# A change to a kernel

A Trainium2 kernel in raw Bass. Each change is traced through the code before it is run; then its result is given, and at the end why.

## The inputs

From the reference program:

~~~python
kernel_name = 'mk_gnn_preln_d2_gnn_r64_6a6c5a'
~~~

The reference program's inputs, by name, type and shape:

~~~text
x: float32 [100000, 48]
src: int32 [25000]
dst: int32 [25000]
edge_attr_40: float32 [25000, 40]
edge_type_8: int32 [25000]
edge_weight: float32 [25000]
edge_weight1: float32 [25000, 1]
node_type_119: int32 [100000]
node_vec: float32 [100000]
L0_gnn_W1: float32 [48, 40]
L0_gnn_b1: float32 [48]
L0_gnn_W2: float32 [48, 48]
L0_gnn_b2: float32 [48]
L0_gnn_emb: float32 [119, 32]
L0_gnn_adaptW: float32 [32, 32]
L0_gnn_gamma: float32 [48]
L0_gnn_beta: float32 [48]
L1_gnn_weight1: float32 [8, 48, 48]
L1_gnn_weight2: float32 [8, 48, 48]
L1_gnn_bias1: float32 [48]
L1_gnn_bias2: float32 [48]
~~~

## The kernel

This version passes the check below. Parts that the changes do not touch are left out, as marked.

~~~python
from contextlib import ExitStack
import concourse.bass as bass
from concourse import mybir
import numpy as np
F32 = mybir.dt.float32
I32 = mybir.dt.int32
ALU = mybir.AluOpType
ACT = mybir.ActivationFunctionType
CONSTS = 13 * 16
AX_X = mybir.AxisListType.X
P = 128
N = 100000
E = 25000
H = 48
RAD = 40
NREL = 8
NTYPE = 119
GEMB = 32
CUTOFF = 6.0
EPS = 1e-5
TILES = 4
BE = TILES * P
NBLOCK = -(-E // BE)
NR = 16
NP = NBLOCK * P * NR
NULL = N
DUMP = NP - 2 * P
assert NULL < DUMP and NP >= N
TW = H + 2
AW = H + 1
G1 = 2 * TILES + NR
G2 = TILES + NR
KW = (G2 + TILES) * H
CW1 = NREL * H
KC = CW1 // P
OFF = -1.0e30
ADDS = 16 * TILES
HALF = 64
SLOTS = 4
ROUNDS = NBLOCK // SLOTS
LOOPS = NBLOCK // 2
assert NBLOCK == 2 * LOOPS + 1 == SLOTS * ROUNDS + 1 and CW1 == KC * P
def build(nc, table, edge_idx, edge_rows, edge_feat, dist, norm, rel, w1t, b1, w2b, embt, adaptt,
          gamma, beta, rw1, rb1, rw2, rb2, out):
    agg0 = nc.dram_tensor("agg0", [NP, AW], F32).ap()
    agg1 = nc.dram_tensor("agg1", [NP, H], F32).ap()
    kept = nc.dram_tensor("kept", [NBLOCK, P, KW], F32).ap()
    x_mid = nc.dram_tensor("x_mid", [NBLOCK, P, NR * H], F32).ap()
    table_chunks = table.rearrange("(c p r) w -> c p (r w)", p=P, r=NR)
    agg0_chunks = agg0.rearrange("(c p r) w -> c p (r w)", p=P, r=NR)
    agg1_chunks = agg1.rearrange("(c p r) w -> c p (r w)", p=P, r=NR)
    out_chunks = out.rearrange("(c p r) w -> c p (r w)", p=P, r=NR)
    with ExitStack() as ctx:
        def sb(name, shape, dt=F32):
            return ctx.enter_context(nc.sbuf_tensor(name, shape, dt))
        def sem(name):
            return ctx.enter_context(nc.semaphore(name))
        def pair_of(make, name, *args):
            return [make(f"{name}_{s}", *args) for s in range(2)]
        def slots_of(make, name, *args):
            return [make(f"{name}_{s}", *args) for s in range(SLOTS)]
        ident = sb("ident", [P, P])
        iota_type = sb("iota_type", [P, NTYPE])
        iota_rel = sb("iota_rel", [P, NREL])
        earlier = sb("earlier", [P, 2 * P])
        dump_id = sb("dump_id", [P, TILES // 2, 2])
        zeros = sb("zeros", [P, NR * AW])
        bias_rows = sb("bias_rows", [P, NR, H])
        half_pi = sb("half_pi", [P, 1])
        eps = sb("eps", [P, 1])
        w1t_sb = sb("w1t_sb", [RAD, H])
        b1_sb = sb("b1_sb", [P, 1])
        w2b_sb = sb("w2b_sb", [P, H])
        embt_sb = sb("embt_sb", [GEMB, NTYPE])
        adaptt_sb = sb("adaptt_sb", [GEMB, GEMB])
        ada = sb("ada", [GEMB, NTYPE])
        q_sb = sb("q_sb", [NTYPE, NTYPE])
        gamma_b = sb("gamma_b", [P, H])
        beta_b = sb("beta_b", [P, H])
        rb2_b = sb("rb2_b", [P, H])
        rw1_sb = sb("rw1_sb", [H + NREL, CW1])
        rw2_sb = sb("rw2_sb", [P, KC, HALF])
        dist_sb = sb("dist_sb", [P, NBLOCK * TILES])
        cw_a = sb("cw_a", [P, NBLOCK * TILES])
        cw_b = sb("cw_b", [P, NBLOCK * TILES])
        cw_all = sb("cw_all", [P, NBLOCK * TILES])
        idx = pair_of(sb, "idx", [P, 2 * TILES], I32)
        rows = pair_of(sb, "rows", [P, BE], I32)
        feat = pair_of(sb, "feat", [RAD, BE])
        nodes = pair_of(sb, "nodes", [P, G1, TW])
        once = pair_of(sb, "once", [P, TILES], I32)
        kept_out = pair_of(sb, "kept_out", [P, G2 + TILES, H])
        sums = pair_of(sb, "sums", [P, TILES, AW])
        stats = sb("stats", [P, G1, 6])
        mean2 = sb("mean2", [P, G1])
# ... lines 96 to 125 left out
        chunk_x = pair_of(sb, "chunk_x", [P, NR, TW])
        norm_all = sb("norm_all", [P, NBLOCK * TILES])
        rel_all = sb("rel_all", [P, NBLOCK * TILES], I32)
        dkey = pair_of(sb, "dkey", [P, TILES], I32)
        once1 = pair_of(sb, "once1", [P, TILES], I32)
# ... lines 131 to 152 left out
        ygam = sb("ygam", [P, G2, H])
        h2 = sb("h2", [P, TILES, H + NREL])
        h2n = sb("h2n", [P, TILES, H])
        h2_t = sb("h2_t", [H + NREL, BE])
        hid1 = sb("hid1", [P, KC, BE])
        msg1_t = sb("msg1_t", [P, BE // 2])
# ... lines 159 to 163 left out
        def psum(name, shape):
            return ctx.enter_context(nc.psum_tensor(name, shape, F32))
# ... lines 166 to 171 left out
        consts_in = sem("consts_in")
        rw1_in = sem("rw1_in")
        rb1_in = sem("rb1_in")
        agg0_set = sem("agg0_set")
        agg1_set = sem("agg1_set")
        idx_in = pair_of(sem, "idx_in")
# ... lines 178 to 193 left out
        S = {n: sem(n) for n in names1 + names2}
# ... lines 195 to 199 left out
        adds0_done = sem("adds0_done")
        adds1_done = sem("adds1_done")
        added1 = pair_of(sem, "added1")
        x_stored = pair_of(sem, "x_stored")
        last_in = slots_of(sem, "last_in")
        out_done = sem("out_done")
        x_beta_done = sem("x_beta_done")
        out_stored = slots_of(sem, "out_stored")
        pool_set = sem("pool_set")
        vec_set = sem("vec_set")
        act_set = sem("act_set")
        pe_set = sem("pe_set")
        sp_steps = sem("sp_steps")
        pool_steps = sem("pool_steps")
        act_steps = sem("act_steps")
        pe_steps = sem("pe_steps")
        def hold(eng, steps, semaphore, value):
            eng.wait_ge(semaphore, value)
            eng.sem_inc(steps, 1)
        def ready(b):
            return b + 3
        def free1(b):
            return b + 2
        def free2(b):
            return b + 1
        def run(eng, block_body):
            with eng.Fori(0, ROUNDS) as i:
                for s in range(SLOTS):
                    block_body(i, s)
            block_body(ROUNDS, 0)
        def skewed(eng, turn):
            turn(0, 0, True, False, False, False)
            turn(0, 1, True, True, False, False)
            turn(1, 0, True, True, True, False)
            turn(1, 1, True, True, True, True)
            with eng.Fori(2, LOOPS) as i:
                turn(i, 0, True, True, True, True)
                turn(i, 1, True, True, True, True)
            turn(LOOPS, 0, True, True, True, True)
            turn(LOOPS, 1, False, True, True, True)
            turn(LOOPS + 1, 0, False, False, True, True)
            turn(LOOPS + 1, 1, False, False, False, True)
        def place(t):
            return (t % 2) * 2 + t // 2
        ps_hidden = [ps_h, ps_k[1]]
        def gate_rows(t):
            return (ps_m, ps_k[0])[t // 2][:, t % 2 * H:(t % 2 + 1) * H]
        blk = ctx.enter_context(nc.Block())
        @blk.sync
        def _(sp):
            def bc(a, n):
                return a.rearrange("(o n) -> o n", o=1).to_broadcast([P, n])
            def flat(a):
                return a.rearrange("o p w -> (o p) w")
            def stage1_early(i, s):
                b = i * 2 + s
                hold(sp, sp_steps, S["h1_done"], free2(b))
                sp.dma_start(feat[s][:, :], edge_feat[bass.ds(b, 1)].rearrange("o f e -> (o f) e")).then_inc(feat_in[s], 16)
                hold(sp, sp_steps, S["stats_done"], free2(b))
                hold(sp, sp_steps, S["same_done"], free2(b))
                hold(sp, sp_steps, S["once_done"], free2(b))
                sp.dma_start(idx[s][:, :], flat(edge_idx[bass.ds(b, 1)])).then_inc(idx_in[s], 16)
                sp.dma_start(rows[s][:, :], edge_rows[bass.ds(b, 1), BE:2 * BE].to_broadcast([P, BE])).then_inc(rows_in[s], 16)
            def stage1_late(i, s):
                b = i * 2 + s
                hold(sp, sp_steps, S["msg_done"], free2(b))
                hold(sp, sp_steps, S["hid_done"], free2(b))
                sp.dma_start(nodes[s][:, 2 * TILES:G1, :].rearrange("p r w -> p (r w)"),
                             flat(table_chunks[bass.ds(b, 1)])).then_inc(chunk_in[s], 16)
            def stage1_store(i, s):
                b = i * 2 + s
                sp.dma_start(flat(agg1_chunks[bass.ds(b, 1)]), bias_rows[:, :, :].rearrange("p r w -> p (r w)")).then_inc(agg1_set, 16)
                hold(sp, sp_steps, S["kept_done"], ready(b))
                sp.dma_start(flat(kept[bass.ds(b, 1)]), kept_out[s][:, :, :].rearrange("p r w -> p (r w)")).then_inc(kept_stored[s], 16)
            sp.dma_start(adaptt_sb[:, :], adaptt).then_inc(consts_in, 16)
            sp.dma_start(embt_sb[:, :], embt).then_inc(consts_in, 16)
            sp.dma_start(dist_sb[:, :], dist).then_inc(consts_in, 16)
            sp.dma_start(w1t_sb[:, :], w1t).then_inc(consts_in, 16)
            for h in (0, HALF):
                sp.dma_start(b1_sb[h:h + H, :], b1.rearrange("(n o) -> n o", o=1)).then_inc(consts_in, 16)
                sp.dma_start(w2b_sb[h:h + H + 1, :], w2b).then_inc(consts_in, 16)
            sp.dma_start(gamma_b[:, :], bc(gamma, H)).then_inc(consts_in, 16)
            sp.dma_start(beta_b[:, :], bc(beta, H)).then_inc(consts_in, 16)
            sp.dma_start(rb2_b[:, :], bc(rb2, H)).then_inc(consts_in, 16)
            sp.dma_start(norm_all[:, :], norm).then_inc(consts_in, 16)
            sp.dma_start(rel_all[:, :], rel).then_inc(consts_in, 16)
            sp.wait_ge(vec_set, 3)
            for s in range(2):
                stage1_early(0, s)
                stage1_late(0, s)
            stage1_early(1, 0)
            stage1_late(1, 0)
            stage1_early(1, 1)
            stage1_store(0, 0)
            stage1_late(1, 1)
            with sp.Fori(2, LOOPS) as i:
                stage1_early(i, 0)
                stage1_store(i - 2, 1)
                stage1_late(i, 0)
                stage1_early(i, 1)
                stage1_store(i - 1, 0)
                stage1_late(i, 1)
            stage1_early(LOOPS, 0)
            stage1_store(LOOPS - 2, 1)
            stage1_late(LOOPS, 0)
            stage1_store(LOOPS - 1, 0)
            stage1_store(LOOPS - 1, 1)
            stage1_store(LOOPS, 0)
            sp.wait_ge(kept_stored[0], 16 * (LOOPS + 1))
            sp.wait_ge(kept_stored[1], 16 * LOOPS)
            sp.wait_ge(added0[0], ADDS * (LOOPS + 1))
            sp.wait_ge(added0[1], ADDS * LOOPS)
            def stage2_idx(i, s):
                b = i * 2 + s
                hold(sp, sp_steps, S["tot_done"], free2(b))
                sp.dma_start(idx[s][:, :], flat(edge_idx[bass.ds(b, 1)])).then_inc(idx2_in[s], 16)
            def stage2_rows(i, s):
                b = i * 2 + s
                hold(sp, sp_steps, S["same1_done"], free2(b))
                hold(sp, sp_steps, S["once1_done"], free2(b))
                sp.dma_start(rows[s][:, :], edge_rows[bass.ds(b, 1), 0:BE].to_broadcast([P, BE])).then_inc(rows2_in[s], 16)
                sp.dma_start(dkey[s][:, :], flat(edge_idx[bass.ds(b, 1), :, 0:TILES])).then_inc(rows2_in[s], 16)
            def stage2_chunk(i, s, first):
                b = i * 2 + s
                hold(sp, sp_steps, S["x2_done"], free2(b))
                if not first:
                    hold(sp, sp_steps, x_stored[s], i * 16)
                sp.dma_start(agg_in[s][:, TILES:G2, :].rearrange("p r w -> p (r w)"),
                             flat(agg0_chunks[bass.ds(b, 1)])).then_inc(agg_chunk_in[s], 16)
                sp.dma_start(kept_in[s][:, :, :].rearrange("p r w -> p (r w)"), flat(kept[bass.ds(b, 1)])).then_inc(kept_got[s], 16)
                sp.dma_start(chunk_x[s][:, :, :].rearrange("p r w -> p (r w)"), flat(table_chunks[bass.ds(b, 1)])).then_inc(kept_got[s], 16)
            def stage2_store(i, s):
                b = i * 2 + s
                hold(sp, sp_steps, S["x2_done"], ready(b))
                sp.dma_start(flat(x_mid[bass.ds(b, 1)]), x2[s][:, TILES:G2, :].rearrange("p r w -> p (r w)")).then_inc(x_stored[s], 16)
            for s in range(2):
                stage2_idx(0, s)
                stage2_chunk(0, s, True)
            with sp.Fori(0, LOOPS - 1) as i:
                for s in range(2):
                    stage2_idx(i + 1, s)
                    stage2_rows(i, s)
                    stage2_store(i, s)
                    stage2_chunk(i + 1, s, False)
            stage2_idx(LOOPS, 0)
            stage2_rows(LOOPS - 1, 0)
            stage2_store(LOOPS - 1, 0)
# ... lines 347 to 354 left out
            sp.wait_ge(added1[1], ADDS * LOOPS)
            def stage3_loads(i, s, first):
                b = i * SLOTS + s
                if not first:
                    hold(sp, sp_steps, out_done, b - SLOTS + 3)
                    hold(sp, sp_steps, out_stored[s], i * 16)
                sp.dma_start(agg_last[s][:, :], flat(agg1_chunks[bass.ds(b, 1)])).then_inc(last_in[s], 16)
                sp.dma_start(x_last[s][:, :], flat(x_mid[bass.ds(b, 1)])).then_inc(last_in[s], 16)
            for s in range(SLOTS):
                stage3_loads(0, s, True)
            with sp.Fori(1, ROUNDS) as i:
                for s in range(SLOTS):
                    stage3_loads(i, s, False)
            stage3_loads(ROUNDS, 0, False)
            for s in range(SLOTS):
                sp.wait_ge(out_stored[s], 16 * (ROUNDS + (s == 0)))
        @blk.gpsimd
        def _(pool):
            nc.gpsimd.memset(zeros[:, :], 0.0).then_inc(pool_set, 1)
            nc.gpsimd.memset(ident[:, :], 0.0).then_inc(pool_set, 1)
            nc.gpsimd.memset(earlier[:, :], 1.0).then_inc(pool_set, 1)
            nc.gpsimd.memset(rw1_sb[:, :], OFF).then_inc(pool_set, 1)
            nc.gpsimd.memset(gate_in[0][:, :], 1.0).then_inc(pool_set, 1)
            nc.gpsimd.memset(gate_in[1][:, :], 1.0).then_inc(pool_set, 1)
            nc.gpsimd.memset(rw2_sb[:, :, :], 0.0).then_inc(pool_set, 1)
            nc.gpsimd.memset(half_pi[:, :], float(np.pi / 2)).then_inc(pool_set, 1)
            nc.gpsimd.memset(eps[:, :], EPS).then_inc(pool_set, 1)
            nc.gpsimd.iota(iota_type[:, :], pattern=[[1, NTYPE]], base=0, channel_multiplier=0,
                           allow_small_or_imprecise_dtypes=True).then_inc(pool_set, 1)
            nc.gpsimd.iota(iota_rel[:, :], pattern=[[1, NREL]], base=0, channel_multiplier=0,
                           allow_small_or_imprecise_dtypes=True).then_inc(pool_set, 1)
            nc.gpsimd.iota(dump_id[:, :, :], pattern=[[0, TILES // 2], [P, 2]], base=DUMP, channel_multiplier=1,
                           allow_small_or_imprecise_dtypes=True).then_inc(pool_set, 1)
            pool.wait_ge(pool_set, 12)
            nc.gpsimd.affine_select(out=ident[:, :], in_=ident[:, :], compare_op=ALU.not_equal, fill=1.0, base=0,
                                    pattern=[[-1, P]], channel_multiplier=1).then_inc(pool_set, 1)
            nc.gpsimd.affine_select(out=earlier[:, P:2 * P], in_=earlier[:, P:2 * P], compare_op=ALU.is_gt, fill=0.0,
                                    base=0, pattern=[[-1, P]], channel_multiplier=1).then_inc(pool_set, 1)
            pool.sem_inc(adds0_done, 2)
            pool.sem_inc(adds1_done, 2)
            def was_added0(i, s):
                hold(pool, adds0_done, added0[s], (i + 1) * ADDS)
            def was_added1(i, s):
                hold(pool, adds1_done, added1[s], (i + 1) * ADDS)
            def gather_ends(i, s, half):
                b = i * 2 + s
                if half == 0:
                    hold(pool, pool_steps, idx_in[s], (i + 1) * 16)
                    hold(pool, pool_steps, S["hid_ends_done"], free2(b))
                    hold(pool, pool_steps, S["zdst_done"], free2(b))
                else:
                    hold(pool, pool_steps, S["msg_done"], free2(b))
                for t in range((1 - half) * TILES, (2 - half) * TILES):
                    pool.indirect_dma_start(nodes[s][:, t, :], None, table,
                                            bass.IndirectOffsetOnAxis(ap=idx[s][:, t:t + 1], axis=0)).then_inc(ends_in[s], 16)
            def add0(i, s, q):
                b = i * 2 + s
                if q == 0:
                    hold(pool, pool_steps, S["once_done"], ready(b))
                    hold(pool, pool_steps, S["sums_copied"], ready(b))
                else:
                    hold(pool, pool_steps, added0[s], i * ADDS + 32 * q)
                for t in (2 * q, 2 * q + 1):
                    pool.indirect_dma_start(agg0, bass.IndirectOffsetOnAxis(ap=once[s][:, t:t + 1], axis=0),
                                            sums[s][:, t, :], None, compute_op=ALU.add).then_inc(added0[s], 16)
            for s in range(2):
                gather_ends(0, s, 0)
                gather_ends(0, s, 1)
            gather_ends(1, 0, 0)
            pool.wait_ge(agg0_set, 16 * NBLOCK)
            add0(0, 0, 0)
            gather_ends(1, 0, 1)
            add0(0, 0, 1)
            with pool.Fori(1, LOOPS) as i:
                gather_ends(i, 1, 0)
                was_added0(i - 1, 0)
                add0(i - 1, 1, 0)
                gather_ends(i, 1, 1)
                add0(i - 1, 1, 1)
                gather_ends(i + 1, 0, 0)
                was_added0(i - 1, 1)
                add0(i, 0, 0)
                gather_ends(i + 1, 0, 1)
                add0(i, 0, 1)
            was_added0(LOOPS - 1, 0)
            add0(LOOPS - 1, 1, 0)
            add0(LOOPS - 1, 1, 1)
            was_added0(LOOPS - 1, 1)
            add0(LOOPS, 0, 0)
            add0(LOOPS, 0, 1)
            pool.wait_ge(added0[0], ADDS * (LOOPS + 1))
            def gather_agg0(i, s):
                b = i * 2 + s
                hold(pool, pool_steps, idx2_in[s], (i + 1) * 16)
                hold(pool, pool_steps, S["ydiv_done"], free2(b))
                for t in range(TILES):
                    pool.indirect_dma_start(agg_in[s][:, t, :], None, agg0,
                                            bass.IndirectOffsetOnAxis(ap=idx[s][:, TILES + t:TILES + t + 1], axis=0)).then_inc(agg_ends_in[s], 16)
            def add1(i, s):
                b = i * 2 + s
                hold(pool, pool_steps, S["once1_done"], ready(b))
                hold(pool, pool_steps, S["sums1_copied"], ready(b))
                for q in range(TILES // 2):
                    if q:
                        hold(pool, pool_steps, added1[s], i * ADDS + 32 * q)
                    for t in (2 * q, 2 * q + 1):
                        pool.indirect_dma_start(agg1, bass.IndirectOffsetOnAxis(ap=once1[s][:, t:t + 1], axis=0),
                                                sums1[s][:, t, :], None, compute_op=ALU.add).then_inc(added1[s], 16)
            for i, s in ((0, 0), (0, 1), (1, 0), (1, 1), (2, 0)):
                gather_agg0(i, s)
            pool.wait_ge(agg1_set, 16 * NBLOCK)
            gather_agg0(2, 1)
            add1(0, 0)
            gather_agg0(3, 0)
            was_added1(0, 0)
            add1(0, 1)
            with pool.Fori(2, LOOPS - 1) as i:
                gather_agg0(i + 1, 1)
                was_added1(i - 2, 1)
                add1(i - 1, 0)
                gather_agg0(i + 2, 0)
                was_added1(i - 1, 0)
                add1(i - 1, 1)
            was_added1(LOOPS - 3, 1)
            add1(LOOPS - 2, 0)
            for i, s in ((LOOPS - 2, 1), (LOOPS - 1, 0), (LOOPS - 1, 1), (LOOPS, 0)):
# ... lines 481 to 484 left out
        def _(pe):
# ... lines 486 to 491 left out
            nc.tensor.matmul(ps_q[0:NTYPE, 0:NTYPE], embt_sb[:, :], ada[:, :], start=True, stop=True).then_inc(pe_set, 1)
            pe.wait_ge(pool_set, 14)
            pe.wait_ge(vec_set, 2)
            def h1(i, s):
                b = i * 2 + s
                hold(pe, pe_steps, feat_in[s], (i + 1) * 16)
                hold(pe, pe_steps, S["gate_in_done"], free2(b))
                for h in range(2):
                    last = nc.tensor.matmul(ps_hidden[s][HALF * h:HALF * h + H, 0:BE // 2], w1t_sb[:, :],
                                            feat[s][:, h * (BE // 2):(h + 1) * (BE // 2)], start=True, stop=True)
                last.then_inc(S["h1_done"], 1)
            def sums_of_pairs(s, width, m, at):
                for q in range(TILES // 2):
                    a = 2 * q
                    nc.tensor.matmul(ps_s[:, a * width:(a + 1) * width], same_a[s][:, q, :], m[:, at(a), :], start=True, stop=False)
                    nc.tensor.matmul(ps_s[:, a * width:(a + 1) * width], same_b[s][:, q, 0:P], m[:, at(a + 1), :], start=False, stop=True)
                    last = nc.tensor.matmul(ps_s[:, (a + 1) * width:(a + 2) * width], same_b[s][:, q, P:2 * P], m[:, at(a + 1), :],
                                            start=True, stop=True)
                return last
            def stage1(i, s):
                b = i * 2 + s
                hold(pe, pe_steps, S["onehot_done"], ready(b))
                hold(pe, pe_steps, S["onehot_copied"], free1(b))
                for t in range(TILES):
                    last = nc.tensor.transpose(ps_t[0:NTYPE, t * P:(t + 1) * P], onehot[:, t, :], ident[:, :])
                last.then_inc(S["onehot_t_done"], 1)
                hold(pe, pe_steps, S["onehot_copied"], ready(b))
                hold(pe, pe_steps, S["logit_done"], free1(b))
                for t in range(TILES):
                    last = nc.tensor.matmul(ps_q[:, t * NTYPE:(t + 1) * NTYPE], onehot_t[:, t, :], q_sb[:, :], start=True, stop=True)
                last.then_inc(S["q_done"], 1)
                hold(pe, pe_steps, S["gate_in_done"], ready(b))
                hold(pe, pe_steps, S["msg_done"], free1(b))
                for t in range(TILES):
                    h = HALF * (t // 2)
                    last = nc.tensor.matmul(gate_rows(t), gate_in[s][h:h + H + 1, t % 2 * P:(t % 2 + 1) * P],
                                            w2b_sb[h:h + H + 1, :], start=True, stop=True)
                last.then_inc(S["gate_done"], 1)
                hold(pe, pe_steps, S["same_done"], ready(b))
                hold(pe, pe_steps, S["msg_done"], ready(b))
                hold(pe, pe_steps, S["sums_copied"], free1(b))
                sums_of_pairs(s, AW, msg, lambda t: t).then_inc(S["sums_done"], 1)
            h1(0, 0)
            h1(0, 1)
            with pe.Fori(0, LOOPS - 1) as i:
                stage1(i, 0)
                stage1(i, 1)
                h1(i + 1, 0)
                h1(i + 1, 1)
            stage1(LOOPS - 1, 0)
            stage1(LOOPS - 1, 1)
            h1(LOOPS, 0)
            stage1(LOOPS, 0)
            pe.wait_ge(rw1_in, 32)
            pe.wait_ge(rb1_in, 16 * NREL)
            def stage2(i, s, y, e, d, f):
                b = i * 2 + s
                if e:
                    hold(pe, pe_steps, S["rel_done"], ready(b - 1))
                    hold(pe, pe_steps, S["h2_done"], ready(b - 1))
                    hold(pe, pe_steps, S["h2t_copied"], free1(b - 1))
                    for t in range(TILES):
                        last = nc.tensor.transpose(ps_t[0:H + NREL, t * P:(t + 1) * P], h2[:, t, :], ident[:, :])
                    last.then_inc(S["h2t_done"], 1)
                if d:
                    hold(pe, pe_steps, S["m1_copied"], ready(b - 2))
                    hold(pe, pe_steps, S["msg1_done"], free1(b - 2))
                    for t in range(TILES // 2):
                        last = nc.tensor.transpose(ps_q[:, t * P:(t + 1) * P], msg1_t[:, t * P:(t + 1) * P], ident[:, :])
                    last.then_inc(S["m1t_done"], 1)
                if f:
                    hold(pe, pe_steps, S["same1_done"], ready(b - 3))
                    hold(pe, pe_steps, S["msg1_done"], ready(b - 3))
                    hold(pe, pe_steps, S["sums1_copied"], free1(b - 3))
                    sums_of_pairs(1 - s, H, msg1[1 - s], place).then_inc(S["sums1_done"], 1)
                if e:
                    hold(pe, pe_steps, S["h2t_copied"], ready(b - 1))
                    for k in range(KC):
                        hold(pe, pe_steps, S[f"relu{k}_done"], free1(b - 1))
                        nc.tensor.matmul(ps_k[k][:, :], rw1_sb[:, k * P:(k + 1) * P], h2_t[:, :],
                                         start=True, stop=True).then_inc(S[f"k{k}_done"], 1)
                if e:
                    hold(pe, pe_steps, S["m1_copied"], free1(b - 1))
                    for k in range(KC):
                        hold(pe, pe_steps, S[f"relu{k}_done"], ready(b - 1))
                        for h in range(2):
                            last = nc.tensor.matmul(ps_m[HALF * h:HALF * (h + 1), 0:BE // 2], rw2_sb[:, k, :],
                                                    hid1[:, k, h * (BE // 2):(h + 1) * (BE // 2)], start=(k == 0), stop=(k == KC - 1))
                    last.then_inc(S["m1_done"], 1)
            skewed(pe, stage2)
        @blk.scalar
        def _(act):
            for n in ("onehot_copied", "gate_in_done", "std_done", "hid_ends_done", "hid_done", "sums_copied", "ysq_done",
                      "ystd_done", "esq_done", "estd_done", "h2_done", "h2t_copied", "relu0_done", "relu1_done",
                      "relu2_done", "m1_copied", "sums1_copied"):
                act.sem_inc(S[n], 2)
            act.wait_ge(pool_set, 12)
            with act.Fori(0, NBLOCK) as c:
                act.dma_start(agg0_chunks[bass.ds(c, 1)].rearrange("o p w -> (o p) w"), zeros[:, :]).then_inc(agg0_set, 16)
            act.dma_start(rw1_sb[0:H, :], rw1).then_inc(rw1_in, 16)
            act.dma_start(rw2_sb[:, :, 0:H], rw2.rearrange("(k p) h -> p k h", p=P)).then_inc(rw1_in, 16)
            for r in range(NREL):
                act.dma_start(rw1_sb[H + r:H + r + 1, r * H:(r + 1) * H], rb1.rearrange("(o n) -> o n", o=1)).then_inc(rb1_in, 16)
            act.wait_ge(vec_set, 4)
            nc.scalar.activation(cw_b[:, :], cw_a[:, :], ACT.Sin, bias=half_pi[:, :], scale=-float(np.pi) / CUTOFF).then_inc(act_set, 1)
            def gate_hidden(i, s):
                b = i * 2 + s
                hold(act, act_steps, S["h1_done"], ready(b))
                hold(act, act_steps, S["gate_done"], free2(b))
                for h in (0, HALF):
                    last = nc.scalar.activation(gate_in[s][h:h + H, :], ps_hidden[s][h:h + H, 0:BE // 2], ACT.Silu,
                                                bias=b1_sb[h:h + H, :], scale=1.0)
                last.then_inc(S["gate_in_done"], 1)
            def turned_and_std(i, s):
                b = i * 2 + s
                hold(act, act_steps, S["onehot_t_done"], ready(b))
                hold(act, act_steps, S["q_done"], free1(b))
                nc.scalar.copy(onehot_t[:, :, :].rearrange("p t e -> p (t e)"), ps_t[0:NTYPE, :]).then_inc(S["onehot_copied"], 1)
                hold(act, act_steps, S["var_done"], ready(b))
                hold(act, act_steps, S["rstd_done"], free1(b))
                nc.scalar.activation(std[:, :], var[:, :], ACT.Sqrt, bias=eps[:, :], scale=1.0 / H).then_inc(S["std_done"], 1)
            def hidden_and_sums(i, s):
                b = i * 2 + s
                hold(act, act_steps, S["kept_done"], free2(b))
                hold(act, act_steps, S["shift_done"], ready(b))
                for r in range(G2):
                    at = r + TILES
                    row = nc.scalar.activation(hid[s][:, r, :], nodes[s][:, at, 0:H], ACT.Relu, bias=shift[s][:, at:at + 1],
                                               scale=rstd[s][:, at:at + 1], accum_out=hsum[s][:, r:r + 1])
                    if r == TILES - 1:
                        row.then_inc(S["hid_ends_done"], 1)
                row.then_inc(S["hid_done"], 1)
                hold(act, act_steps, adds0_done, free2(b))
                hold(act, act_steps, S["sums_done"], ready(b))
                nc.scalar.copy(sums[s][:, :, :].rearrange("p t w -> p (t w)"), ps_s[:, 0:TILES * AW]).then_inc(S["sums_copied"], 1)
            act.wait_ge(consts_in, CONSTS)
            turned_and_std(0, 0)
            with act.Fori(0, LOOPS) as i:
                gate_hidden(i, 0)
                gate_hidden(i, 1)
                hidden_and_sums(i, 0)
                turned_and_std(i, 1)
                hidden_and_sums(i, 1)
                turned_and_std(i + 1, 0)
            gate_hidden(LOOPS, 0)
            hidden_and_sums(LOOPS, 0)
            def stage2(i, s, y, e, d, f):
                b = i * 2 + s
                if e:
                    hold(act, act_steps, S["ecen_done"], ready(b - 1))
                    hold(act, act_steps, S["evar_done"], free1(b - 1))
                    nc.scalar.activation(sq[:, :, :], cen[:, :, :], ACT.Square).then_inc(S["esq_done"], 1)
                if y:
                    hold(act, act_steps, S["ycen_done"], ready(b))
                    hold(act, act_steps, S["yvar_done"], free1(b))
                    nc.scalar.activation(ysq[:, :, :], ycen2[:, :, :], ACT.Square).then_inc(S["ysq_done"], 1)
                if d:
# ... lines 649 to 662 left out
                if e:
# ... lines 664 to 667 left out
                    hold(act, act_steps, S["k2_done"], free1(b - 1))
                    nc.scalar.copy(h2_t[:, :], ps_t[0:H + NREL, :]).then_inc(S["h2t_copied"], 1)
                if f:
                    hold(act, act_steps, adds1_done, free2(b - 3))
# ... lines 672 to 679 left out
            def stage3(i, s):
                b = i * SLOTS + s
                hold(act, act_steps, out_done, ready(b))
                act.dma_start(out_chunks[bass.ds(b, 1)].rearrange("o p w -> (o p) w"), out_sb[s][:, :]).then_inc(out_stored[s], 16)
            run(act, stage3)
        @blk.vector
        def _(dve):
# ... lines 687 to 694 left out
            V = nc.vector
            def cols(a, n):
                return a.unsqueeze(2).to_broadcast([P, a.shape[1], n])
            def each(a, n):
                return a.unsqueeze(1).to_broadcast([P, n, a.shape[1]])
# ... lines 700 to 714 left out
            dve.wait_ge(act_set, 5)
            dve.wait_ge(pool_set, 14)
            def same_node(s, keys):
                for q in range(TILES // 2):
                    a = 2 * q
                    V.tensor_scalar(same_a[s][:, q, :], rows[s][:, a * P:(a + 1) * P], keys[:, a:a + 1], None, ALU.is_equal)
                    last = V.tensor_scalar(same_b[s][:, q, :], rows[s][:, a * P:(a + 2) * P],
                                           keys[:, a + 1:a + 2], None, ALU.is_equal)
                return last
            def count_ahead(s, keys, work, counts):
                for t in range(TILES):
                    a = t - t % 2
                    n = P * (1 + t % 2)
                    last = V.scalar_tensor_tensor(out=work[:, t, 0:n], in0=rows[s][:, a * P:a * P + n], scalar=keys[:, t:t + 1],
                                                  in1=earlier[:, 2 * P - n:2 * P], op0=ALU.is_equal, op1=ALU.mult,
                                                  accum_out=counts[:, t:t + 1])
                return last
            dump = dump_id[:, :, :].rearrange("p q a -> p (q a)")
            def keep_hidden(i, s):
                b = i * 2 + s
                dve.wait_ge(S["hid_done"], ready(b))
                V.tensor_scalar(hmean[:, :], hsum[s][:, :], -1.0 / H, None, ALU.mult).then_inc(S["hmean_done"], 1)
                dve.wait_ge(S["hmean_done"], ready(b))
                V.tensor_tensor(kept_out[s][:, 0:G2, :], hid[s][:, :, :], cols(hmean[:, :], H), ALU.add).then_inc(S["kept_done"], 1)
            def stage1(i, s, behind, first):
                b = i * 2 + s
                keys = idx[s][:, TILES:2 * TILES]
# ... lines 742 to 747 left out
                for r in range(G1):
                    last = V.bn_stats(stats[:, r, :], nodes[s][:, r, 0:H])
                last.then_inc(S["stats_done"], 1)
                dve.wait_ge(S["stats_done"], ready(b))
                def of(n):
                    return stats[:, :, n:n + 1].rearrange("p r o -> p (r o)")
# ... lines 754 to 769 left out
                node_w = nodes[s][:, 0:TILES, H:H + 1].rearrange("p t o -> p (t o)")
                V.tensor_tensor(coef[:, :], node_w, cw_all[:, bass.ds(b * TILES, TILES)], ALU.mult).then_inc(S["coef_done"], 1)
                dve.wait_ge(S["turned_done"], ready(b))
                dve.wait_ge(adds0_done, free2(b))
# ... lines 774 to 777 left out
                V.scalar_tensor_tensor(out=shift[s][:, :], in0=mean2[:, :], scalar=-0.5, in1=rstd[s][:, :], op0=ALU.mult,
                                       op1=ALU.mult).then_inc(S["shift_done"], 1)
                if not first:
                    dve.wait_ge(kept_stored[s], i * 16)
                V.tensor_tensor(kept_out[s][:, G2:G2 + TILES, :], nodes[s][:, TILES:2 * TILES, 0:H], each(beta_b[:, :], TILES), ALU.add)
                dve.wait_ge(S["shift_done"], ready(b))
                for t in range(TILES):
                    last = V.tensor_scalar(zdst[:, t, :], nodes[s][:, t, 0:H], rstd[s][:, t:t + 1], shift[s][:, t:t + 1],
                                           ALU.mult, ALU.add)
                last.then_inc(S["zdst_done"], 1)
                if behind:
                    keep_hidden(i + s - 1, 1 - s)
# ... lines 790 to 794 left out
                for t in range(TILES):
                    last = V.scalar_tensor_tensor(out=junk_q[:, t, :], in0=iota_type[:, :],
                                                  scalar=nodes[s][:, t, H + 1:H + 2].bitcast(I32),
                                                  in1=ps_q[:, t * NTYPE:(t + 1) * NTYPE], op0=ALU.is_equal, op1=ALU.mult,
                                                  accum_out=logit[:, t:t + 1])
                last.then_inc(S["logit_done"], 1)
                dve.wait_ge(S["logit_done"], ready(b))
                dve.wait_ge(S["hdst_done"], ready(b))
                dve.wait_ge(S["gate_done"], ready(b))
                for t in range(TILES):
                    last = V.scalar_tensor_tensor(out=msg_raw[:, t, :], in0=gate_rows(t), scalar=logit[:, t:t + 1],
                                                  in1=hdst[:, t, :], op0=ALU.add, op1=ALU.mult, accum_out=msum[:, t:t + 1])
                last.then_inc(S["raw_done"], 1)
                dve.wait_ge(S["raw_done"], ready(b))
                V.tensor_scalar(mmean[:, :], msum[:, :], -1.0 / H, None, ALU.mult).then_inc(S["mmean_done"], 1)
# ... lines 810 to 814 left out
            stage1(0, 1, True, True)
            with dve.Fori(1, LOOPS) as i:
                stage1(i, 0, True, False)
                stage1(i, 1, True, False)
            stage1(LOOPS, 0, True, False)
            keep_hidden(LOOPS, 0)
            def stage2(i, s, y, e, d, f):
# ... lines 822 to 838 left out
                if e:
                    dve.wait_ge(S["emean_done"], ready(b - 1))
                    V.tensor_tensor(cen[:, :, :], x2[1 - s][:, 0:TILES, :], cols(nmean[:, :], H), ALU.add).then_inc(S["ecen_done"], 1)
                    dve.wait_ge(S["h2t_done"], free1(b - 1))
                    V.tensor_tensor(h2[:, :, H:H + NREL], each(iota_rel[:, :], TILES),
                                    rel_all[:, bass.ds((b - 1) * TILES, TILES)].unsqueeze(2).to_broadcast([P, TILES, NREL]),
                                    ALU.is_equal).then_inc(S["rel_done"], 1)
                if y:
# ... lines 847 to 878 left out
                if d:
# ... lines 880 to 884 left out
                    V.tensor_tensor(msg1[s][:, :, :], ps_q[:, 0:2 * P].rearrange("p (t h) -> p t h", t=TILES)[:, :, 0:H],
                                    cols(norm_all[:, bass.ds((b - 2) * TILES, TILES)], H), ALU.mult).then_inc(S["msg1_done"], 1)
                if y:
                    dve.wait_ge(S["ynrm_done"], ready(b))
# ... lines 889 to 893 left out
            def stage3(i, s):
                b = i * SLOTS + s
                dve.wait_ge(last_in[s], (i + 1) * 32)
                V.tensor_tensor(x_beta[s % 2][:, :, :], x_last[s][:, :].rearrange("p (r h) -> p r h", r=NR), each(beta_b[:, :], NR),
                                ALU.add).then_inc(x_beta_done, 1)
                dve.wait_ge(x_beta_done, ready(b))
                V.scalar_tensor_tensor(out=out_sb[s][:, :], in0=agg_last[s][:, :], scalar=0.0,
                                       in1=x_beta[s % 2][:, :, :].rearrange("p r h -> p (r h)"),
                                       op0=ALU.max, op1=ALU.add).then_inc(out_done, 1)
            run(dve, stage3)
def kernel(**inputs):
    import concourse.bacc as bacc
    from concourse.bass_utils import run_bass_kernel_spmd
    a = {k: np.asarray(v) for k, v in inputs.items()}
    ep = NBLOCK * BE
    def edges(v, fill=0):
        full = np.full((ep,), fill, v.dtype)
        full[:E] = v.reshape(-1)
        return full.reshape(NBLOCK, TILES, P)
    def columns(v):
        return v.transpose(0, 2, 1)
    src, dst = edges(a["src"], NULL), edges(a["dst"], NULL)
    table = np.zeros((NP, TW), np.float32)
    table[:N, :H] = a["x"]
    table[:N, H] = a["node_vec"]
    table[:N, H + 1] = a["node_type_119"].astype(np.int32).view(np.float32)
    feat = np.zeros((ep, RAD), np.float32)
    feat[:E] = a["edge_attr_40"]
    arrays = {
        "table": table,
        "edge_idx": np.concatenate([columns(dst), columns(src)], 2),
        "edge_rows": np.concatenate([dst.reshape(NBLOCK, BE), src.reshape(NBLOCK, BE)], 1),
        "edge_feat": feat.reshape(NBLOCK, BE, RAD).transpose(0, 2, 1),
        "dist": columns(edges(a["edge_weight"])).transpose(1, 0, 2).reshape(P, NBLOCK * TILES),
        "norm": columns(edges(a["edge_weight1"]))[:, :, [0, 2, 1, 3]].transpose(1, 0, 2).reshape(P, NBLOCK * TILES),
        "rel": columns(edges(a["edge_type_8"])).transpose(1, 0, 2).reshape(P, NBLOCK * TILES),
        "w1t": a["L0_gnn_W1"].T,
        "b1": a["L0_gnn_b1"],
# ... lines 932 to 935 left out
        "beta": a["L0_gnn_beta"],
        "rw1": a["L1_gnn_weight1"].transpose(1, 0, 2).reshape(H, CW1),
        "rb1": a["L1_gnn_bias1"],
        "rw2": a["L1_gnn_weight2"].reshape(CW1, H),
        "rb2": a["L1_gnn_bias2"],
    }
    nc = bacc.Bacc("TRN2", target_bir_lowering=False, num_devices=1)
    given, aps = {}, []
    for name, v in arrays.items():
        v = np.ascontiguousarray(v)
        given[f"in_{name}"] = v
        aps.append(nc.dram_tensor(f"in_{name}", v.shape, mybir.dt.from_np(v.dtype), kind="ExternalInput").ap())
    out = nc.dram_tensor("out_0", (NP, H), F32, kind="ExternalOutput").ap()
# ... lines 949 to 952 left out
~~~

## The check

Each version is built for the chip and then run in the instruction-level simulator with its race detector on. The run must end, and the outputs must be finite and agree with the reference within bounds. A version can fail by a data race, a semaphore race, a deadlock, NaN or inf, wrong values, a read of memory that it has not written, or a refusal by the build. The simulator fills memory that was never written with NaN and refuses most reads of bytes that still belong to an earlier tile.

## Change 1, to the kernel above

~~~diff
--- before.py
+++ after.py
@@ -38,6 +38,8 @@
 HALF = 64
 SLOTS = 4
 ROUNDS = NBLOCK // SLOTS
+ZEROS_ACT = NBLOCK // 3
+ZEROS_MID = NBLOCK * 3 // 4
 LOOPS = NBLOCK // 2
 assert NBLOCK == 2 * LOOPS + 1 == SLOTS * ROUNDS + 1 and CW1 == KC * P
 def build(nc, table, edge_idx, edge_rows, edge_feat, dist, norm, rel, w1t, b1, w2b, embt, adaptt,
@@ -251,6 +253,10 @@
                 return a.rearrange("(o n) -> o n", o=1).to_broadcast([P, n])
             def flat(a):
                 return a.rearrange("o p w -> (o p) w")
+            def zero_chunks(first, last):
+                sp.wait_ge(pool_set, 1)
+                with sp.Fori(first, last) as c:
+                    sp.dma_start(flat(agg0_chunks[bass.ds(c, 1)]), zeros[:, :]).then_inc(agg0_set, 16)
             def stage1_early(i, s):
                 b = i * 2 + s
                 hold(sp, sp_steps, S["h1_done"], free2(b))
@@ -271,6 +277,7 @@
                 sp.dma_start(flat(agg1_chunks[bass.ds(b, 1)]), bias_rows[:, :, :].rearrange("p r w -> p (r w)")).then_inc(agg1_set, 16)
                 hold(sp, sp_steps, S["kept_done"], ready(b))
                 sp.dma_start(flat(kept[bass.ds(b, 1)]), kept_out[s][:, :, :].rearrange("p r w -> p (r w)")).then_inc(kept_stored[s], 16)
+            stage1_early(0, 0)
             sp.dma_start(adaptt_sb[:, :], adaptt).then_inc(consts_in, 16)
             sp.dma_start(embt_sb[:, :], embt).then_inc(consts_in, 16)
             sp.dma_start(dist_sb[:, :], dist).then_inc(consts_in, 16)
@@ -283,13 +290,20 @@
             sp.dma_start(rb2_b[:, :], bc(rb2, H)).then_inc(consts_in, 16)
             sp.dma_start(norm_all[:, :], norm).then_inc(consts_in, 16)
             sp.dma_start(rel_all[:, :], rel).then_inc(consts_in, 16)
+            stage1_late(0, 0)
+            stage1_early(0, 1)
+            stage1_late(0, 1)
+            zero_chunks(ZEROS_ACT, ZEROS_MID)
+            stage1_early(1, 0)
+            zero_chunks(ZEROS_MID, NBLOCK)
+            stage1_late(1, 0)
+            sp.wait_ge(pool_set, 12)
+            sp.dma_start(rw1_sb[0:H, :], rw1).then_inc(rw1_in, 16)
+            sp.dma_start(rw2_sb[:, :, 0:H], rw2.rearrange("(k p) h -> p k h", p=P)).then_inc(rw1_in, 16)
+            for r in range(NREL):
+                sp.dma_start(rw1_sb[H + r:H + r + 1, r * H:(r + 1) * H], rb1.rearrange("(o n) -> o n", o=1)).then_inc(rb1_in, 16)
+            stage1_early(1, 1)
             sp.wait_ge(vec_set, 3)
-            for s in range(2):
-                stage1_early(0, s)
-                stage1_late(0, s)
-            stage1_early(1, 0)
-            stage1_late(1, 0)
-            stage1_early(1, 1)
             stage1_store(0, 0)
             stage1_late(1, 1)
             with sp.Fori(2, LOOPS) as i:
@@ -421,9 +435,9 @@
                 gather_ends(0, s, 0)
                 gather_ends(0, s, 1)
             gather_ends(1, 0, 0)
+            gather_ends(1, 0, 1)
             pool.wait_ge(agg0_set, 16 * NBLOCK)
             add0(0, 0, 0)
-            gather_ends(1, 0, 1)
             add0(0, 0, 1)
             with pool.Fori(1, LOOPS) as i:
                 gather_ends(i, 1, 0)
@@ -585,13 +599,10 @@
                       "ystd_done", "esq_done", "estd_done", "h2_done", "h2t_copied", "relu0_done", "relu1_done",
                       "relu2_done", "m1_copied", "sums1_copied"):
                 act.sem_inc(S[n], 2)
+            act.wait_ge(pool_set, 1)
+            with act.Fori(0, ZEROS_ACT) as c:
+                act.dma_start(agg0_chunks[bass.ds(c, 1)].rearrange("o p w -> (o p) w"), zeros[:, :]).then_inc(agg0_set, 16)
             act.wait_ge(pool_set, 12)
-            with act.Fori(0, NBLOCK) as c:
-                act.dma_start(agg0_chunks[bass.ds(c, 1)].rearrange("o p w -> (o p) w"), zeros[:, :]).then_inc(agg0_set, 16)
-            act.dma_start(rw1_sb[0:H, :], rw1).then_inc(rw1_in, 16)
-            act.dma_start(rw2_sb[:, :, 0:H], rw2.rearrange("(k p) h -> p k h", p=P)).then_inc(rw1_in, 16)
-            for r in range(NREL):
-                act.dma_start(rw1_sb[H + r:H + r + 1, r * H:(r + 1) * H], rb1.rearrange("(o n) -> o n", o=1)).then_inc(rb1_in, 16)
             act.wait_ge(vec_set, 4)
             nc.scalar.activation(cw_b[:, :], cw_a[:, :], ACT.Sin, bias=half_pi[:, :], scale=-float(np.pi) / CUTOFF).then_inc(act_set, 1)
             def gate_hidden(i, s):
~~~

### Trace

1. The diff, hunk by hunk.
   - Constants: `ZEROS_ACT = NBLOCK // 3` and `ZEROS_MID = NBLOCK * 3 // 4`.
   - SP gains `zero_chunks(first, last)`. It waits on `pool_set`, reads `zeros`, writes `agg0` chunks and increments `agg0_set`.
   - SP: `stage1_early(0, 0)` moves ahead of the constant loads. It touches `feat[0]`, `idx[0]`, `rows[0]` and their semaphores.
   - SP: after the constants come late(0,0), early(0,1), late(0,1), zeros, early(1,0), zeros, late(1,0), the `rw1`/`rw2`/`rb1` loads and early(1,1). Only then comes `sp.wait_ge(vec_set, 3)`.
   - Pool: `gather_ends(1, 0, 1)` moves ahead of the `agg0_set` wait and `add0(0, 0, 0)`.
   - ACT: it waits `pool_set` 1, zeroes the first chunks, then waits 12. The weight loads leave this queue.

2. Does the zeroing cover all of `agg0`? E = 25000 and BE = 512, so NBLOCK = 49, LOOPS = 24 and ROUNDS = 12. ZEROS_ACT = 16 and ZEROS_MID = 147 // 4 = 36. ACT writes chunks 0..15. SP writes 16..35 and 36..48. That is 16 + 20 + 13 = 49 chunks, each once, and 49 * 16 = 784 increments. Pool waits `agg0_set, 16 * NBLOCK` = 784, the full total. The Trainium skill's DMA page says a shared semaphore misleads when the waited value is below what the DMAs in flight can fill. Here the value is reachable only when every DMA has fully landed, so two issuing queues make no difference. `agg0` is first touched otherwise by `add0(0, 0, 0)`, which is still after that wait.

3. Is `zeros` written before value 1 of `pool_set` can be seen? The first Pool instruction is the memset of `zeros` with `.then_inc(pool_set, 1)`; eleven more increments follow from the same engine. Could a later memset supply the first increment? The skill's GPSIMD page has each Q7 core take instruction N+1 only after its share of N, and completion needs all eight cores. So N+1 cannot complete before N. The warning there about cores running ahead concerns reads without a semaphore wait. Here a semaphore completion is waited on, so value 1 means the `zeros` memset has landed. Nothing printed writes `zeros` later, and the second `zero_chunks` repeats a wait already met.

4. Can the early `stage1_early(0, 0)` block before the constants are issued? For b = 0, free2 = 1. It needs `h1_done`, `stats_done`, `same_done` and `once_done` at 1, which come from starting increments. ACT's starting increments are printed at the head of its body, before any wait. Those of PE and DVE fall in lines left out. Had they sat behind a `consts_in` wait, a cycle would form. No printed line shows such a placement: DVE's left-out head comes before `V = nc.vector` and all printed vector work. This remains unseen and is not a finding.

5. Do the early loads now run before something that the `vec_set` 3 wait protected? Early and late write `feat`, `idx`, `rows` and `nodes[:, 2*TILES:G1]`. No printed setup instruction writes any of these. The one item in this stretch that SP reads from SBUF and another engine may produce is `bias_rows`, in `stage1_store`, and `sp.wait_ge(vec_set, 3)` still stands immediately before `stage1_store(0, 0)`.

6. Are constants still loaded before their readers, given that `feat_in` no longer implies anything about `vec_set`? The count is adaptt, embt, dist, w1t, four for b1/w2b, gamma, beta, rb2, norm and rel: 13, matching `CONSTS`. ACT has `act.wait_ge(consts_in, CONSTS)` before `turned_and_std` and `gate_hidden`. PE reads `w1t_sb` in h1. Its preamble reads `embt_sb` and `ada`, and its own wait on constants is in left-out lines. A partial value of this shared semaphore would not identify a load, so only the full one could have served that preamble. PE also waits `pool_set` 14 and `vec_set` 2 before h1.

7. Does SP finish its second zeroing without needing Pool's adds? `stage1_early(1, 0)` has b = 2 and free2 = 3. `h1_done` 3 comes from h1(0,0), which needs `feat_in[0]` 16, issued. `stats_done` 3 needs the gathers of block 0 and `chunk_in[0]` from late(0,0), issued. `once_done` 3 sits behind `adds0_done` >= free2(0) = 1, and Pool puts 2 there before any gather. So early(1,0) passes, and `zero_chunks(36, 49)` follows with no wait on any add. No cycle.

8. Pool now needs `gather_ends(1, 0, 1)` before the adds: `hold(pool, pool_steps, S["msg_done"], free2(b))` with b = 2 asks for 3, i.e. block 0's messages. Does block 0's message depend on an add? DVE's chain uses logit, hdst and gate; PE's gate needs `msg_done` free1(0) = 2 and `gate_in_done` 3. The message chain carries no `added0` wait. The half-0 gather before it needs `hid_ends_done` 3, which ACT issues before its `adds0_done` hold, and that hold asks for only 1 anyway. The gather overwrites `nodes[0][:, 0:4]`; the zdst, coef, logit and statistics reads of block 0 precede `msg_done`. It reads `idx[0]` at `idx_in[0]` 32, already waited. `add0(0,0)` uses `once[0]` and `sums[0]`, which this gather does not touch.

9. Next, `stage1_late(1, 0)` wants `msg_done` 3 and `hid_done` 3, both of block 0 and both before any add hold. `stage1_early(1, 1)` has b = 3 and wants 4 from block 1: `once_done` 4 requires `adds0_done` free2(1) = 2, already there. Block 1's data came from early(0,1), late(0,1) and its two Pool gathers. The first middle trip i = 2 begins with early(2,0), asking for 5 from block 2, where `adds0_done` 3 is needed. `was_added0(0, 0)` provides it after `add0(0, 0, 1)`, which by then has its 784. Last trips are unchanged.

10. Moved weight loads: `rw1_sb` is filled with OFF and `rw2_sb` with 0 by Pool's fourth and seventh instructions, and `sp.wait_ge(pool_set, 12)` precedes the DMAs. The writes are disjoint: rows 0..47, then row 48+r in columns r*48..r*48+47. `rw1_in` gets 32 and `rb1_in` 128, as PE waits before stage 2. All are plain copies, legal on SP. The waits lost with ACT's block were none; `act.wait_ge(pool_set, 12)` still covers `half_pi` and `eps`.

11. Sequence per buffer on SP is kept: early 0,1,2,3; late 0,1,2; store 0; late 3. The counts in `idx_in`, `feat_in`, `rows_in` and `chunk_in` therefore mean the same blocks. SBUF is unchanged.

12. Weighing: no fault appears in the printed lines. The riskiest new access is the SP and ACT read of `zeros` at `pool_set` 1, closed by Pool's in-order first memset. Next is the early(0,0) start, which rests on unseen starting increments. The forecast is that the version passes.

Verdict before the run: it passes the check (chance of passing: 87 in 100).

### Result

The version passed the check.

## Why change 1 passed

A near version failed with a data race:

~~~text
RaceCondition: Single-core race (core 0)
READ(half_pi) without proper synchronization with prior op WRITE(half_pi) which is Pool instruction #12, but this READ is only synchronized with Pool instructions through #5.
Prior Instruction I-578 :  PL Memset out=[dt.float32@half_pi_set:[[1, 128], [1, 1]]] mode=Const constant=1070141403  update:S[pool_set]++1
Current Instruction I-1932 : ACT Activation wait:S[vec_set]>=4 out=[dt.float32@cw_b_set:[[196, 128], [1, 196]]] in=[dt.float32@cw_a_set:[[196, 128], [1, 196]], dt.float32@half_pi_set:[[1, 128], [1, 1]], -0.5235987755982988, 0] func=ActivationFunctionType.Sin  update:S[act_set]++1
~~~

From that version to this one:

~~~diff
--- before.py
+++ after.py
@@ -603,4 +603,5 @@
             with act.Fori(0, ZEROS_ACT) as c:
                 act.dma_start(agg0_chunks[bass.ds(c, 1)].rearrange("o p w -> (o p) w"), zeros[:, :]).then_inc(agg0_set, 16)
+            act.wait_ge(pool_set, 12)
             act.wait_ge(vec_set, 4)
             nc.scalar.activation(cw_b[:, :], cw_a[:, :], ACT.Sin, bias=half_pi[:, :], scale=-float(np.pi) / CUTOFF).then_inc(act_set, 1)
~~~

The easiest place to break was ACT's setup. The change starts the zero stores after `act.wait_ge(pool_set, 1)`, which covers only Pool's first memset, `zeros`. The Sin activation reads `bias=half_pi[:, :]`, filled by Pool's eighth memset. The line that keeps this right is `act.wait_ge(pool_set, 12)`, now between the zero loop and `act.wait_ge(vec_set, 4)`. Twelve increments are issued before Pool's own wait for 12, so the value means all twelve have completed.

The near version lacks only that line. Its message says the read of `half_pi` conflicts with Pool instruction #12 while ACT is synchronized only through #5. If `half_pi`, the eighth memset, is #12, the first is #5, which is exactly what a wait for 1 reaches. `vec_set` at 4 gave ACT no later Pool point by the checker's account.

The deciding rule comes from the message and the code: a wait orders a read only after the increments it counts and what those increments follow, and here a wait for DVE's semaphore did not stand in for one on Pool's. The architecture page agrees that engines synchronize only through semaphores. In the old kernel the same wait for 12 stood before the zero loop and protected the Sin.

On a chip. No chip run of this version is shown, and a pass in the simulator leaves that open.

The trace in hindsight. The forecast was right. Step 10 decided it: `act.wait_ge(pool_set, 12)` "still covers `half_pi` and `eps`", the line the near version lacks. The last step ranked `zeros` as riskiest and did not name this read.

Step 3 undercounts in "eleven more increments follow from the same engine": thirteen follow, eleven before Pool's wait for 12 and two from `affine_select` after it. Its conclusion about value 1 stands.

Step 5 is false in "The one item in this stretch that SP reads from SBUF": `zero_chunks` reads `zeros`, and `stage1_store` reads `kept_out`. Both have waits, `pool_set` 1 and `kept_done`.

Step 9 is false in "both before any add hold": DVE passes `dve.wait_ge(adds0_done, free2(b))` before block 0's message. It asks for 1 and Pool's starting increment gives 2.

Steps 4 and 6 rested on left-out lines; the pass settles both for the checker: no deadlock at the early loads, and no fault over PE's constants.

To carry over. When a setup wait is split so that early DMAs start at a lower count, list every later read on that engine, activation bias tiles included, and check that the full count is still waited for before the first of them. Do not count on a wait for another engine's semaphore to replace it, unless that engine's increment itself follows the full count, by its own wait or through a chain of waits.
